# A change to a kernel

A Trainium2 kernel in raw Bass. Each change is traced through the code before it is run; then its result is given, and at the end why.

## The inputs

From the reference program:

~~~python
kernel_name = 'mk_flamingo_gated_d1_seqx_r2_4460f4'
~~~

The reference program's inputs, by name, type and shape:

~~~text
x: float32 [4, 1024, 512]
ctx_1024: float32 [4, 1024, 512]
g_xattn: float32 [1]
g_ffn: float32 [1]
L0_ffn_w_gate: float32 [1536, 512]
L0_ffn_w_up: float32 [1536, 512]
L0_ffn_w_down: float32 [512, 1536]
~~~

## The kernel

This version passes the check below.

~~~python
from contextlib import ExitStack
import concourse.bass as bass
import numpy as np
from concourse import mybir
ALU = mybir.AluOpType
ACT = mybir.ActivationFunctionType
AX = mybir.AxisListType
F32 = mybir.dt.float32
F32R = mybir.dt.float32r
F16 = mybir.dt.float16
I16 = mybir.dt.int16
U16 = mybir.dt.uint16
RMAX = bass.bass_isa.ReduceOp.max
B, T, H, NH, HD, I = 4, 1024, 512, 16, 32, 1536
N = B * T
NT = N // 128
OT = I // 128
CC = H // 128
NCH = N // 512
MAGIC = 12582912.0
QMAX = 32767.0
SCALE = float(np.float32(1.0) / np.sqrt(np.float32(HD)))
NQ = B * NH // 4
NHALF = 2 * NQ
LEAD = 3
class Program:
    def __init__(self, nc, ctx):
        self.nc, self.ctx = nc, ctx
        self.q = {e: [] for e in ("pe", "act", "dve", "pool", "sp")}
        self.sems, self.count = {}, {}
        self.seen = {e: {} for e in self.q}
    def sem(self, name):
        if name not in self.sems:
            self.sems[name] = self.ctx.enter_context(self.nc.semaphore(name))
            self.count[name] = 0
        return self.sems[name]
    def wait(self, eng, waits):
        for t in waits:
            if t is None:
                continue
            name, value = t
            if self.seen[eng].get(name, 0) >= value:
                continue
            self.seen[eng][name] = value
            s = self.sems[name]
            self.q[eng].append(lambda e, s=s, value=value: e.wait_ge(s, value))
    def op(self, eng, fn, waits, sig=True):
        self.wait(eng, waits)
        if not sig:
            self.q[eng].append(fn)
            return None
        name = "s_" + eng
        s = self.sem(name)
        self.count[name] += 1
        self.q[eng].append(lambda e: fn(e).then_inc(s, 1))
        return (name, self.count[name])
    def dma(self, key, out, in_, *waits, eng="sp"):
        self.wait(eng, waits)
        s = self.sem("d_" + key)
        self.count["d_" + key] += 16
        self.q[eng].append(lambda e: e.dma_start(out, in_).then_inc(s, 16))
        return ("d_" + key, self.count["d_" + key])
    def barrier(self):
        now = [(n, v) for n, v in self.count.items()]
        for e in self.q:
            self.wait(e, now)
    def mm(self, o, l, r, start, stop, *w, sig=False, skip=False):
        return self.op("pe", lambda e: e.matmul(o, l, r, start=start, stop=stop, skip_group_check=skip), w, sig)
    def tr(self, o, i, ident, *w, sig=False):
        return self.op("pe", lambda e: e.transpose(o, i, ident), w, sig)
    def act(self, o, i, f, *w, scale=1.0, bias=0.0):
        return self.op("act", lambda e: e.activation(o, i, f, bias=bias, scale=scale), w)
    def tt(self, eng, o, a, b, op, *w, sig=True):
        return self.op(eng, lambda e: e.tensor_tensor(o, a, b, op), w, sig)
    def ts(self, eng, o, a, s1, s2, op0, op1, *w, sig=True):
        if op1 is None:
            return self.op(eng, lambda e: e.tensor_scalar(o, a, s1, None, op0), w, sig)
        return self.op(eng, lambda e: e.tensor_scalar(o, a, s1, s2, op0, op1), w, sig)
    def stt(self, o, a, s, b, op0, op1, *w):
        return self.op("dve", lambda e: e.scalar_tensor_tensor(o, a, s, b, op0, op1), w)
    def maxabs(self, o, i, *w):
        return self.op("dve", lambda e: e.tensor_reduce(o, i, AX.X, ALU.max, apply_absolute_value=True), w)
    def rowmax(self, o, i, *w):
        return self.op("dve", lambda e: e.tensor_reduce(o, i, AX.X, ALU.max), w)
    def rowmin(self, o, i, *w):
        return self.op("dve", lambda e: e.tensor_reduce(o, i, AX.X, ALU.min), w)
    def product_max(self, o, a, b, acc, *w):
        return self.op("dve", lambda e: e.tensor_tensor_reduce(out=o, in0=a, in1=b, scale=1.0, scalar=0.0, op0=ALU.mult,
                                                               op1=ALU.max, accum_out=acc), w)
    def recip(self, o, i, *w):
        return self.op("dve", lambda e: e.reciprocal(o, i), w)
    def copy(self, eng, o, i, *w):
        return self.op(eng, lambda e: e.tensor_copy(o, i), w)
    def fill(self, eng, o, v, *w):
        return self.op(eng, lambda e: e.memset(o, v), w)
class Arena:
    def __init__(self, nc):
        self.nc, self.at, self.end = nc, (nc.sbuf_base + 63) // 64 * 64, nc.sbuf_usable_end // 64 * 64
    def __call__(self, name, shape, dt):
        size = int(np.prod(shape[1:])) * {F32: 4, F32R: 4, F16: 2, I16: 2, U16: 2}[dt]
        t = self.nc.alloc_sbuf_tensor_at(name, shape, dt, offset=self.at)
        self.at += (size + 63) // 64 * 64
        assert self.at <= self.end, (name, self.at, self.end)
        return t
def flamingo_block_kernel(nc, x, ctx_in, gx, gf, wg, wu, wd, cos_d, sin_d, id_d, bias_d, out):
    with ExitStack() as ctx:
        P = Program(nc, ctx)
        A = Arena(nc)
        build(nc, ctx, P, A, x, ctx_in, gx, gf, wg, wu, wd, cos_d, sin_d, id_d, bias_d, out)
        block = ctx.enter_context(nc.Block())
        @block.sync
        def _(e):
            for f in P.q["sp"]:
                f(e)
        @block.tensor
        def _(e):
            for f in P.q["pe"]:
                f(e)
        @block.vector
        def _(e):
            for f in P.q["dve"]:
                f(e)
        @block.scalar
        def _(e):
            for f in P.q["act"]:
                f(e)
        @block.gpsimd
        def _(e):
            for f in P.q["pool"]:
                f(e)
def build(nc, ctx, P, A, x, ctx_in, gx, gf, wg, wu, wd, cos_d, sin_d, id_d, bias_d, out):
    x2_d = nc.dram_tensor("x2_scratch", (N, H), F32).ap()
    gate_d = nc.dram_tensor("gate_scratch", (OT, 128, N), F32).ap()
    up_d = nc.dram_tensor("up_scratch", (OT, 128, N), F32).ap()
    wt_d = [[nc.dram_tensor(f"wt{m}{j}_scratch", (128, OT, H), F16).ap() for j in range(2)] for m in range(3)]
    xr = x.rearrange("b (i p) c -> b p i c", p=128)
    cr = ctx_in.rearrange("b (i p) c -> b p i c", p=128)
    x_rows = x.rearrange("b t c -> (b t) c")
    out_rows = out.rearrange("b t c -> (b t) c")
    x2r = x2_d.rearrange("(b i p) c -> b p i c", b=B, p=128)
    quad = [ctx.enter_context(nc.psum_tensor(f"quad{i}", [128, 1024], F32)) for i in range(4)]
    slotb = [quad[i // 2][:, 512 * (i % 2):512 * (i % 2) + 512] for i in range(4)]
    score = [quad[2][:, 0:512], quad[2][:, 512:1024]]
    num, den = quad[3][:, 0:512], quad[3][:, 512:1024]
    ident = A("ident", [128, 128], F32)
    gg = A("gg", [128, 2], F32)
    tg = A("tg", [128, 2], F32)
    half = A("half", [128, 8], F32)
    mv1 = A("mv1", [128, NT, 2], F32)
    mv2 = A("mv2", [128, NT, 2], F32)
    rs1 = A("rs1", [128, NT], F32)
    rs2 = A("rs2", [128, NT], F32)
    nwt = [A(f"nwt{i}", [128, 8], F32) for i in range(4)]
    ymax = A("ymax", [128, NT], F32)
    red = [A(f"red{i}", [128, 1], F32) for i in range(12)]
    qs = A("qs", [128, 24], F32)
    wmx = A("wmx", [128, 12], F32)
    mxt = A("mxt", [128, 48], F32)
    mxg = A("mxg", [128, 48], F32)
    start_of_phase = A.at
    t_id = P.dma("id", ident[:, :], id_d)
    P.dma("g", gg[:, 0:1], gx.rearrange("(a n) -> a n", a=1).to_broadcast([128, 1]))
    t_g = P.dma("g", gg[:, 1:2], gf.rearrange("(a n) -> a n", a=1).to_broadcast([128, 1]))
    t_tg = P.act(tg[:, :], gg[:, :], ACT.Tanh, t_g)
    t_half = P.fill("pool", half[:, :], -0.5)
    NXL, NWL, NWQ, NP = 4, 3, 2, 4
    cos = A("cos", [128, 8, HD], F32)
    sin = A("sin", [128, 8, HD], F32)
    biasr = A("biasr", [32, T], F32R)
    ones = A("ones", [128, HD], F32)
    xg = [A(f"xg{i}", [128, 8, 128], F32) for i in range(3)]
    cg = [A(f"cg{i}", [128, 8, 128], F32) for i in range(3)]
    xn = A("xn", [128, 8, 128], F32)
    t1 = [A(f"t1{i}", [128, 8, 128], F32) for i in range(2)]
    t2 = A("t2", [128, 8, 128], F32)
    hi = [A(f"hi{i}", [128, T], F32R) for i in range(2)]
    lo = [A(f"lo{i}", [128, T], F32R) for i in range(2)]
    QA = [A(f"QA{i}", [128, 2 * T], F32R) for i in range(4)]
    KA = [A(f"KA{i}", [128, 2 * T], F32R) for i in range(4)]
    Pb = [A(f"P{i}", [128, 4, 512], F32) for i in range(NP)]
    Ps = [A(f"Ps{i}", [128, 4, 512], F32) for i in range(2)]
    numT = A("numT", [128, 512], F32)
    denT = A("denT", [128, 512], F32)
    rdn = [A(f"rdn{i}", [128, 4, 4], F32) for i in range(2)]
    x2s = [A(f"x2s{i}", [128, 8, 128], F32) for i in range(2)]
    cm = [A(f"cm{i}", [128, 2, 16], F32) for i in range(2)]
    crow = [A(f"crow{i}", [16, 128], F32R) for i in range(2)]
    st1 = [A(f"st1{i}", [128, 6], F32) for i in range(2)]
    st2 = A("st2", [128, 8, 4, 6], F32)
    rmx = A("rmx", [128, 8, 4], F32)
    rmn = A("rmn", [128, 8, 4], F32)
    ya = [A(f"ya{i}", [128, 8], F32) for i in range(4)]
    wsc = A("wsc", [128, 12 * 16], F32)
    wrc = A("wrc", [128, 12 * 16], F32)
    x_and_w = A.at
    xl = [A(f"xl{i}", [128, H], F32) for i in range(NXL)]
    A.at = x_and_w
    wl = [A(f"wl{i}", [128, 512], F32) for i in range(NWL)]
    wq = [A(f"wq{i}", [128, 512], F32) for i in range(NWQ)]
    wh = [[A(f"wh{i}{j}", [128, 512], F16) for j in range(2)] for i in range(2)]
    end_of_attention = A.at
    P.dma("cs", cos[:, :, :], cos_d)
    t_cs = P.dma("cs", sin[:, :, :], sin_d)
    t_ones = P.fill("pool", ones[:, :], 1.0)
    slot_free = [None] * 4
    slot_at = [0]
    def slot():
        k = slot_at[0] % 4
        slot_at[0] += 1
        return k, slotb[k]
    rstd_done = [None]
    def rstd(mv, rs, a, last):
        s = slice(8 * a, 8 * a + 8)
        t = P.ts("dve", nwt[0][:, :], mv[:, s, 1], 1e-5, None, ALU.add, None, last, rstd_done[0])
        t0 = P.tt("pool", nwt[1][:, :], nwt[0][:, :], half[:, :], ALU.pow, t, t_half)
        t = P.tt("dve", nwt[2][:, :], nwt[1][:, :], nwt[1][:, :], ALU.mult, t0)
        t = P.tt("dve", nwt[3][:, :], nwt[2][:, :], nwt[0][:, :], ALU.mult, t)
        t = P.ts("dve", nwt[2][:, :], nwt[3][:, :], -0.5, 1.5, ALU.mult, ALU.add, t)
        t = P.tt("dve", rs[:, s], nwt[1][:, :], nwt[2][:, :], ALU.mult, t)
        rstd_done[0] = t
        return t
    xl_free = [None] * NXL
    st_free = [None, None]
    t_rs1 = [None] * B
    t_xl = {}
    def ln1_steps(first, last):
        a, z = 8 * first, 8 * last
        for n in range(a, z + 2):
            if n < z:
                k = n % NXL
                t_xl[n] = P.dma(f"xl{k}", xl[k][:, :], x_rows[128 * n:128 * n + 128, :], xl_free[k])
            if n >= a + 2:
                m = n - 2
                t = P.op("dve", lambda e, m=m: e.bn_stats(st1[m % 2][:, :], xl[m % NXL][:, :]), [t_xl[m], st_free[m % 2]])
                xl_free[m % NXL] = t
                st_free[m % 2] = P.op("dve", lambda e, m=m: e.bn_aggr(mv1[:, m, :], st1[m % 2][:, :]), [t])
                if m % 8 == 7:
                    t_rs1[m // 8] = rstd(mv1, rs1, m // 8, st_free[m % 2])
            yield
    wl_free = [None] * NWL
    wq_free = [None] * NWQ
    wh_free = [[None] * 2, [None] * 2]
    sc_free = [None]
    t_w = [[None] * 4 for _ in range(3)]
    n_w = [0]
    def w_tile(m, k):
        if m < 2:
            return (wg, wu)[m][128 * k:128 * k + 128, :]
        return wd[128 * (k // 3):128 * (k // 3) + 128, 512 * (k % 3):512 * (k % 3) + 512]
    def weight_steps(m):
        loaded, scaled = {}, {}
        def load(k):
            j = n_w[0] % NWL
            n_w[0] += 1
            loaded[k] = (j, P.dma(f"wl{j}", wl[j][:, :], w_tile(m, k), wl_free[j], eng="act"))
        def rounded(k):
            j, t = loaded[k]
            c = k % NWQ
            blk = wl[j][:, :].rearrange("p (b e) -> p b e", e=32)
            rb = wrc[:, 16 * k:16 * k + 16].unsqueeze(2).to_broadcast([128, 16, 32])
            sb = wsc[:, 16 * k:16 * k + 16].unsqueeze(2).to_broadcast([128, 16, 32])
            t = P.tt("dve", blk, blk, rb, ALU.mult, t, t_rc)
            t = P.ts("dve", wl[j][:, :], wl[j][:, :], MAGIC, MAGIC, ALU.add, ALU.subtract, t)
            t = P.tt("pool", wq[c][:, :].rearrange("p (b e) -> p b e", e=32), blk, sb, ALU.mult, t, t_sc, wq_free[c])
            wl_free[j] = t
            scaled[k] = t
            sc_free[0] = t
        def rest(n, h, s, ps, th):
            tl = P.tt("dve", wh[h][1][:, :], ps[:, 0:512], wh[h][0][:, :], ALU.subtract, th, wh_free[h][1])
            slot_free[s] = tl
            for i, tw in ((0, th), (1, tl)):
                if m < 2:
                    dst, src = wt_d[m][i][:, n, :], wh[h][i][:, :]
                else:
                    ct, pc = n // 3, n % 3
                    dst = wt_d[m][i][:, 4 * pc:4 * pc + 4, 128 * ct:128 * ct + 128]
                    src = wh[h][i][:, :].rearrange("p (a n) -> p a n", a=4)
                wh_free[h][i] = P.dma(f"wh{h}{i}", dst, src, tw)
            t_w[m] = wh_free[0] + wh_free[1]
        for k in range(14):
            if k < 12:
                load(k)
            if k >= 2:
                j, t = loaded[k - 2]
                t = P.maxabs(wsc[:, 16 * (k - 2):16 * (k - 2) + 16], wl[j][:, :].rearrange("p (b e) -> p b e", e=32), t, sc_free[0])
                wl_free[j] = t
            yield
        t = P.ts("dve", wsc[:, :], wsc[:, :], 1.0 / 7.0, 1e-12, ALU.mult, ALU.max, t)
        t_rc = P.recip(wrc[:, :], wsc[:, :], t, sc_free[0])
        t_mx = P.rowmax(wmx[:, 4 * m:4 * m + 1], wsc[:, :], t)
        yield
        t_mx = P.op("pool", lambda e: e.partition_all_reduce(wmx[:, 4 * m + 1:4 * m + 2], wmx[:, 4 * m:4 * m + 1], 128, RMAX), [t_mx])
        load(0)
        yield
        load(1)
        yield
        t = P.ts("dve", wmx[:, 4 * m + 2:4 * m + 3], wmx[:, 4 * m + 1:4 * m + 2], 1.0 / 256.0, None, ALU.mult, None, t_mx)
        t = P.recip(wmx[:, 4 * m + 3:4 * m + 4], wmx[:, 4 * m + 2:4 * m + 3], t)
        t_sc = P.ts("dve", wsc[:, :], wsc[:, :], wmx[:, 4 * m + 3:4 * m + 4], None, ALU.mult, None, t)
        for k in range(14):
            if k + 2 < 12:
                load(k + 2)
            late = []
            if k >= 2:
                n = k - 2
                c, h = n % NWQ, n % 2
                s, ps = slot()
                for a in range(4):
                    tp = P.tr(ps[:, 128 * a:128 * a + 128], wq[c][:, 128 * a:128 * a + 128], ident[:, :],
                              scaled[n], slot_free[s], t_id, sig=a == 3)
                wq_free[c] = tp
                th = P.act(wh[h][0][:, :], ps[:, 0:512], ACT.Copy, tp, wh_free[h][0])
                late.append(lambda: rest(n, h, s, ps, th))
            if k < 12:
                late.append(lambda: rounded(k))
            yield lambda: [f() for f in late]
    t_load = [None] * NQ
    xg_free = [None] * 3
    cg_free = [None] * 3
    t_rope = [[None, None] for _ in range(NQ)]
    xn_free = [None]
    t1_free = [None, None]
    t2_free = [None]
    hi_free = [None, None]
    def load_quad(p):
        b, g, k = p // 4, p % 4, p % 3
        c = slice(128 * g, 128 * g + 128)
        tb = P.dma(f"cg{k}", cg[k][:, :, :], cr[b, :, :, c], cg_free[k])
        ta = P.dma(f"xg{k}", xg[k][:, :, :], xr[b, :, :, c], xg_free[k])
        t_load[p] = (ta, tb)
    def normalize(p):
        b, k = p // 4, p % 3
        for i in range(8):
            n = 8 * b + i
            t = P.ts("dve", xn[:, i, :], xg[k][:, i, :], mv1[:, n, 0:1], rs1[:, n:n + 1], ALU.subtract, ALU.mult,
                     t_load[p][0], t_rs1[b], xn_free[0])
        return t
    def rope(p, w, ts_):
        src = cg[p % 3] if w else xn
        v = src[:, :, :].rearrange("p i (h d) -> p i h d", d=HD)
        o1 = t1[w][:, :, :].rearrange("p i (h d) -> p i h d", d=HD)
        o2 = t2[:, :, :].rearrange("p i (h d) -> p i h d", d=HD)
        cb = cos[:, :, :].unsqueeze(2).to_broadcast([128, 8, 4, HD])
        sb = sin[:, :, :].unsqueeze(2).to_broadcast([128, 8, 4, HD])
        ta = P.tt("pool", o1, v, cb, ALU.mult, ts_, t_cs, t1_free[w])
        yield
        P.tt("pool", o2[:, :, :, 0:16], v[:, :, :, 16:32], sb[:, :, :, 0:16], ALU.mult, t2_free[0])
        tb = P.tt("pool", o2[:, :, :, 16:32], v[:, :, :, 0:16], sb[:, :, :, 16:32], ALU.mult)
        yield
        t = P.tt("pool", t1[w][:, :, :], t1[w][:, :, :], t2[:, :, :], ALU.add, ta, tb)
        t2_free[0] = t
        if w == 0:
            xn_free[0] = tb
        t_rope[p][w] = t
        yield
    t_hl = [[None, None] for _ in range(NQ)]
    def transposed(p, w, half):
        s, ps = slot()
        for i in range(4):
            tp = P.tr(ps[:, 128 * i:128 * i + 128], t1[w][:, 4 * half + i, :], ident[:, :], t_rope[p][w], slot_free[s], t_id, sig=i == 3)
        if half:
            t1_free[w] = tp
        c = slice(512 * half, 512 * half + 512)
        th = P.act(hi[w][:, c], ps, ACT.Copy, tp, hi_free[w])
        def later():
            slot_free[s] = tl = P.tt("dve", lo[w][:, c], ps, hi[w][:, c], ALU.subtract, th, hi_free[w])
            t_hl[p][w] = (th, tl)
        return later
    buf_free = [None] * 4
    t_stack = [[None, None] for _ in range(NQ)]
    def stack(p):
        (qh, ql), (kh, kl) = t_hl[p]
        for j in range(2):
            k = 2 * (p % 2) + j
            h0 = 4 * (p % 4) + 2 * j
            for a in range(2):
                r = slice(32 * (2 * j + a), 32 * (2 * j + a) + 32)
                c = slice(a * T, a * T + T)
                for w, dst, rows in ((0, QA[k], ((hi, qh), (hi, qh), (lo, ql))), (1, KA[k], ((hi, kh), (lo, kl), (hi, kh)))):
                    for n, (src, ts_) in enumerate(rows):
                        P.dma(f"st{k}", dst[32 * n:32 * n + 32, c].bitcast(F32), src[w][r, :].bitcast(F32), ts_, buf_free[k])
            for i in range(2):
                t = P.dma(f"st{k}", KA[k][96 + i:97 + i, :].bitcast(F32).rearrange("a (h t) -> a h t", h=2),
                          biasr[16 * i + h0:16 * i + h0 + 2, :].bitcast(F32), t_bias, *t_aux[k])
            t_stack[p][j] = t
        for w in range(2):
            hi_free[w] = t_stack[p][1]
    cm_free = [None, None]
    crow_free = [None, None]
    t_max = [None] * NHALF
    t_c = [None] * NHALF
    def max_step(H, n):
        p, qc, c, h, qt = H // 2, H % 2, n % 2, n // 2 % 4, n // 8
        j, a = h // 2, h % 2
        k = 2 * (p % 2) + j
        q0 = a * T + 512 * qc + 128 * qt
        sl, ps = slot()
        tp = P.mm(ps, QA[k][0:98, q0:q0 + 128], KA[k][0:98, a * T + 512 * c:a * T + 512 * c + 512], True, True,
                  slot_free[sl], t_stack[p][j], *t_aux[k], sig=True)
        t = P.rowmax(cm[H % 2][:, c, 4 * h + qt:4 * h + qt + 1], ps, tp, cm_free[H % 2])
        slot_free[sl] = t
        if n == 31:
            t = P.tt("dve", cm[H % 2][:, 0, :], cm[H % 2][:, 0, :], cm[H % 2][:, 1, :], ALU.max, t)
        t_max[H] = t
    def row_of_maxima(H):
        p, qc, k = H // 2, H % 2, H % 2
        sl, ps = slot()
        tp = P.mm(ps[0:16, 0:128], cm[k][:, 0, :], ident[:, :], True, True, slot_free[sl], t_max[H], t_id, sig=True)
        cm_free[k] = tp
        t = P.act(crow[k][:, :], ps[0:16, 0:128], ACT.Copy, tp, crow_free[k], scale=-1.0)
        slot_free[sl] = t
        for j in range(2):
            u = 2 * (p % 2) + j
            for a in range(2):
                q0 = a * T + 512 * qc
                t_c[H] = P.dma(f"crow{k}", QA[u][98:99, q0:q0 + 512].bitcast(F32).rearrange("a (n q) -> a n q", q=128),
                               crow[k][8 * j + 4 * a:8 * j + 4 * a + 4, :].bitcast(F32), t, t_max[H])
        crow_free[k] = t_c[H]
    S_free = [None, None]
    P_free = [()] * NP
    n_step = [0]
    t_sum = {}
    Ps_free = [None, None]
    def scores(H, kt, h, pb):
        p, qc, j, a = H // 2, H % 2, h // 2, h % 2
        k = 2 * (p % 2) + j
        tp = P.mm(score[a], KA[k][0:99, a * T + 128 * kt:a * T + 128 * kt + 128],
                  QA[k][0:99, a * T + 512 * qc:a * T + 512 * qc + 512], True, True, S_free[a], t_c[H], sig=True)
        t = P.act(Pb[pb][:, h, :], score[a], ACT.Exp, tp, *P_free[pb], scale=SCALE)
        S_free[a] = t
        if qc == 1 and kt == 7:
            buf_free[k] = tp
        return t
    def pair_sum(H, n, b0, b1, t0, t1_):
        t_sum[(H, n)] = P.tt("pool", Ps[n % 2][:, :, :], Pb[b0][:, :, :], Pb[b1][:, :, :], ALU.add, t0, t1_, Ps_free[n % 2])
        for k in (b0, b1):
            P_free[k] = P_free[k] + (t_sum[(H, n)],)
    num_free, den_free, t_num = [None], [None], [None]
    numT_free, denT_free = [None], [None]
    t_numT, t_denT = {}, {}
    def pv_step(H, kt, pb, te):
        p, qc = H // 2, H % 2
        for h in range(4):
            tp = P.mm(num[32 * h:32 * h + 32, :], cg[p % 3][:, kt, 32 * h:32 * h + 32], Pb[pb][:, h, :], kt == 0, kt == 7,
                      num_free[0], te, t_load[p][1], sig=h == 3)
        P_free[pb] = P_free[pb] + (tp,)
        t_num[0] = tp
    def den_step(H, kt, pb, te):
        p, qc = H // 2, H % 2
        if kt % 2 == 1 and kt > 1:
            n = (kt - 3) // 2
            for h in range(4):
                td = P.mm(den[32 * h:32 * h + 32, :], ones[:, :], Ps[n % 2][:, h, :], n == 0, False,
                          den_free[0], t_sum[(H, n)], t_ones, sig=h == 3)
            Ps_free[n % 2] = td
        if kt >= 6:
            for h in range(4):
                tp = P.mm(den[32 * h:32 * h + 32, :], ones[:, :], Pb[pb][:, h, :], False, kt == 7, sig=h == 3)
            P_free[pb] = (tp,)
        if kt == 7:
            if qc == 1:
                cg_free[p % 3] = tp
            num_free[0] = t_numT[H] = P.act(numT[:, :], num, ACT.Copy, t_num[0], numT_free[0])
            den_free[0] = t_denT[H] = P.act(denT[:, :], den, ACT.Copy, tp, denT_free[0])
    x2s_free = [(), ()]
    rdn_free = [None, None]
    t_x2 = {}
    t_store = [None] * NQ
    t_rdn = [None, None]
    def post_den(H):
        qc = H % 2
        sl, ps = slot()
        for i in range(4):
            tp = P.tr(ps[:, 128 * i:128 * i + 128], denT[:, 128 * i:128 * i + 128], ident[:, :], slot_free[sl], t_denT[H], sig=i == 3)
        denT_free[0] = tp
        def later():
            d = ps.rearrange("p (i c) -> p i c", c=128)
            slot_free[sl] = t = P.recip(rdn[qc][:, :, :], d[:, :, 0::32], tp, rdn_free[qc])
            t_rdn[qc] = P.ts("dve", rdn[qc][:, :, :], rdn[qc][:, :, :], tg[:, 0:1], None, ALU.mult, None, t, t_tg)
        return later
    def post_num(H):
        p, qc = H // 2, H % 2
        b, g, k = p // 4, p % 4, p % 3
        y = x2s[p % 2][:, 4 * qc:4 * qc + 4, :]
        sl, ps = slot()
        for i in range(4):
            tp = P.tr(ps[:, 128 * i:128 * i + 128], numT[:, 128 * i:128 * i + 128], ident[:, :], slot_free[sl], t_numT[H], sig=i == 3)
        numT_free[0] = tp
        def later():
            v = ps.rearrange("p (i h d) -> p i h d", i=4, d=HD)
            t = P.tt("dve", y.rearrange("p i (h d) -> p i h d", d=HD), v,
                     rdn[qc][:, :, :].unsqueeze(3).to_broadcast([128, 4, 4, HD]), ALU.mult, tp, t_rdn[qc], *x2s_free[p % 2])
            slot_free[sl] = t
            rdn_free[qc] = t
            t_x2[H] = P.tt("pool", y, y, xg[k][:, 4 * qc:4 * qc + 4, :], ALU.add, t)
            if qc == 1:
                xg_free[k] = t_x2[H]
                t_store[p] = P.dma(f"x2s{p % 2}", x2r[b, :, :, 128 * g:128 * g + 128], x2s[p % 2][:, :, :], t_x2[H - 1], t_x2[H])
        return later
    st2_free = [None]
    t_st2 = [None]
    def post_stats(p, part):
        g, y = p % 4, x2s[p % 2]
        if part < 2:
            for i in range(4 * part, 4 * part + 4):
                t = P.op("dve", lambda e, i=i: e.bn_stats(st2[:, i, g, :], y[:, i, :]), [t_x2[2 * p], t_x2[2 * p + 1], st2_free[0]])
        elif part == 2:
            t = P.rowmax(rmx[:, :, g], y[:, :, :], t_x2[2 * p + 1], st2_free[0])
        else:
            t = P.rowmin(rmn[:, :, g], y[:, :, :], t_x2[2 * p + 1], st2_free[0])
            x2s_free[p % 2] = (t, t_store[p])
        t_st2[0] = t
    t_ym = [None]
    ya_free = [None]
    def ln2(b):
        s = slice(8 * b, 8 * b + 8)
        for i in range(8):
            t = P.op("dve", lambda e, i=i: e.bn_aggr(mv2[:, 8 * b + i, :], st2[:, i, :, :].rearrange("p g s -> p (g s)")), [t_st2[0]])
        ta = P.rowmax(ya[0][:, :], rmx[:, :, :], t_st2[0], ya_free[0])
        tb = P.rowmin(ya[1][:, :], rmn[:, :, :], t_st2[0])
        st2_free[0] = tb
        tr = rstd(mv2, rs2, b, t)
        t = P.tt("dve", ya[2][:, :], ya[0][:, :], mv2[:, s, 0], ALU.subtract, ta, t)
        t = P.tt("dve", ya[3][:, :], mv2[:, s, 0], ya[1][:, :], ALU.subtract, tb)
        t = P.tt("dve", ya[0][:, :], ya[2][:, :], ya[3][:, :], ALU.max, t)
        t = P.tt("dve", ymax[:, s], ya[0][:, :], rs2[:, s], ALU.mult, t, tr)
        ya_free[0] = t
        t_ym[0] = t
    def side():
        for i in range(NWL):
            wl_free[i] = xl_free[i]
        wq_free[0] = xl_free[NWL]
        for m in range(3):
            yield from weight_steps(m)
    def prepare(p):
        yield from rope(p, 1, t_load[p][1])
        yield from rope(p, 0, normalize(p))
    load_quad(0)
    for _ in rope(0, 1, t_load[0][1]):
        pass
    for _ in ln1_steps(0, 1):
        pass
    for _ in rope(0, 0, normalize(0)):
        pass
    load_quad(1)
    load_quad(2)
    t = P.dma("bias", Pb[NP - 1][0:32, 0:2, :].rearrange("p a n -> p (a n)"), bias_d)
    t_bias = P.copy("dve", biasr[:, :], Pb[NP - 1][0:32, 0:2, :].rearrange("p a n -> p (a n)"), t)
    P_free[NP - 1] = (t_bias,)
    t_aux = []
    for i in range(4):
        t_aux.append([P.fill("dve", QA[i][96:128, :].bitcast(F32), 1.0), P.fill("dve", KA[i][96:128, :].bitcast(F32), 1.0)])
    for i in range(4):
        transposed(0, 1 - i // 2, i % 2)()
    stack(0)
    for _ in prepare(1):
        pass
    jobs = [ln1_steps(1, B), side()]
    def side_step():
        while jobs:
            try:
                return next(jobs[0])
            except StopIteration:
                jobs.pop(0)
    def finish(f):
        if f is not None:
            f()
    prev = None
    pending = []
    for g in range(-8 - LEAD, 8 * NHALF + 10):
        hf, s = g // 8, g % 8
        m = g + 8 + LEAD
        p, qc = hf // 2, hf % 2
        inside = 0 <= hf < NHALF
        if hf >= 0 and qc == 0 and s == 4 and 3 <= p + 2 < NQ:
            load_quad(p + 2)
        if hf >= 0 and qc == 0 and s == 6 and p + 2 < NQ:
            while t_rs1[(p + 2) // 4] is None:
                finish(side_step())
            pending.append(prepare(p + 2))
        if pending and next(pending[0], True):
            pending.pop(0)
        if g == -5:
            for i in range(4):
                transposed(1, 1 - i // 2, i % 2)()
            stack(1)
        if hf >= 0 and qc == 0 and s == 0 and 0 < p < NQ - 1:
            stack(p + 1)
        hm, im = m // 8, m % 8
        maxima = 0 <= hm < NHALF
        if maxima:
            max_step(hm, 4 * im)
        if inside:
            pb = n_step[0] % NP
            n_step[0] += 1
            te = [scores(hf, s, 0, pb), scores(hf, s, 1, pb)]
        if maxima:
            max_step(hm, 4 * im + 1)
        if im == 1 and 1 <= hm <= NHALF:
            row_of_maxima(hm - 1)
        if prev is not None:
            pv_step(*prev)
        if maxima:
            max_step(hm, 4 * im + 2)
        if inside:
            te += [scores(hf, s, 2, pb), scores(hf, s, 3, pb)]
        later = None
        if hf >= 0 and qc == 1 and s >= 4 and p + 2 < NQ:
            later = transposed(p + 2, 1 - (s - 4) // 2, s % 2)
        elif s == 2 and 1 <= hf <= NHALF:
            later = post_den(hf - 1)
        elif s == 3 and 1 <= hf <= NHALF:
            later = post_num(hf - 1)
        elif hf >= 0:
            later = side_step()
        if maxima:
            max_step(hm, 4 * im + 3)
        finish(later)
        if prev is not None:
            den_step(*prev)
        if inside:
            P_free[pb] = ()
            if s in (1, 3, 5):
                pair_sum(hf, s // 2, prev[2], pb, prev[3], te[3])
            prev = (hf, s, pb, te[3])
        else:
            prev = None
        if qc == 0 and 1 <= p <= NQ and s in (4, 5, 6, 7):
            post_stats(p - 1, s - 4)
        if qc == 1 and s == 0 and 1 <= p <= NQ and p % 4 == 0:
            ln2(p // 4 - 1)
    while jobs:
        finish(side_step())
    gq_at = A.end - 2 * OT * N
    gq = nc.alloc_sbuf_tensor_at("gq", [128, OT, N], I16, offset=gq_at)
    Wg = [nc.alloc_sbuf_tensor_at(f"Wg{i}", [128, OT, H], F16, offset=A.end - (2 - i) * 2 * OT * H) for i in range(2)]
    A.at = start_of_phase
    x_hi = A("x_hi", [128, CC, N], F16)
    x_lo = A("x_lo", [128, CC, N], F16)
    NEV, GW = 3, 1024
    ev = [A(f"ev{i}", [128, GW], F32) for i in range(NEV)]
    after_x = A.at
    NXF = 4
    xf = [A(f"xf{i}", [128, H], F32) for i in range(NXF)]
    assert A.at <= gq_at
    n_red, n_qs = [0], [0]
    def scalar():
        k = n_qs[0]
        n_qs[0] += 1
        return qs[:, k:k + 1]
    def global_max(src, *w):
        a, b = red[2 * n_red[0]], red[2 * n_red[0] + 1]
        n_red[0] += 1
        t = P.rowmax(a[:, :], src, *w)
        t = P.op("pool", lambda e: e.partition_all_reduce(b[:, :], a[:, :], 128, RMAX), [t])
        return b, t
    def quant_scale(b, f, t, *w):
        s, r = scalar(), scalar()
        if f is None:
            t = P.ts("dve", s, b[:, :], 1.0 / QMAX, 1e-12, ALU.mult, ALU.max, t)
            t = P.recip(r, s, t)
            return s, r, t
        v, r0 = scalar(), scalar()
        t = P.ts("dve", v, b[:, :], f, 1.0 / QMAX, ALU.mult, ALU.mult, t, *w)
        t = P.ts("dve", s, v, 1e-12, None, ALU.max, None, t)
        t = P.recip(r0, s, t)
        t = P.tt("dve", r, r0, f, ALU.mult, t)
        return s, r, t
    end = [(n, v) for n, v in P.count.items()]
    for i in range(2):
        t_wg = P.dma("Wg", Wg[i][:, :, :], wt_d[0][i], *end)
    b0, t = global_max(ymax[:, :], t_ym[0])
    sx, rx, t_sx = quant_scale(b0, None, t)
    fg = scalar()
    fu = scalar()
    P.tt("dve", fg, sx, wmx[:, 2:3], ALU.mult, t_sx)
    t_f = P.tt("dve", fu, sx, wmx[:, 6:7], ALU.mult)
    xf_free = [None] * NXF
    t_xf = {}
    t_xt = {}
    t_x = [None] * NT
    xq_free = [None, None]
    def load_x(n):
        k = n % NXF
        t_xf[n] = P.dma(f"xf{k}", xf[k][:, :], x2_d[128 * n:128 * n + 128, :], xf_free[k], *end)
    def quant_x(n):
        k = n % NXF
        t = P.ts("dve", xf[k][:, :], xf[k][:, :], mv2[:, n, 0:1], rs2[:, n:n + 1], ALU.subtract, ALU.mult, t_xf[n])
        t_xt[n] = P.ts("dve", xf[k][:, :], xf[k][:, :], rx, MAGIC, ALU.mult, ALU.add, t, t_sx)
    def split_x(n):
        k = n % NXF
        z = n % 2
        ps = quad[3][:, 512 * z:512 * z + 512]
        for a in range(4):
            tp = P.tr(ps[:, 128 * a:128 * a + 128], xf[k][:, 128 * a:128 * a + 128], ident[:, :], t_xt[n], xq_free[z], *end, sig=a == 3)
        xf_free[k] = tp
        src = ps.rearrange("p (a n) -> p a n", a=4)
        c = slice(128 * n, 128 * n + 128)
        th = P.act(x_hi[:, :, c], src, ACT.Copy, tp, bias=-MAGIC)
        tl = P.stt(x_lo[:, :, c], src, MAGIC, x_hi[:, :, c], ALU.subtract, ALU.subtract, th)
        xq_free[z] = tl
        t_x[n] = tl
    q_free = [None] * 4
    ev_free = [()] * NEV
    n_ev = [0]
    def project(W, tw, wslot, ot, cp, dst_d, nq):
        z, e = n_ev[0] % nq, n_ev[0] % NEV
        n_ev[0] += 1
        for h in range(2):
            c0 = 1024 * cp + 512 * h
            mms = [(W[0], x_hi, c) for c in range(CC)] + [(W[0], x_lo, c) for c in range(CC)] + [(W[1], x_hi, c) for c in range(CC)]
            for n, (w_, x_, c) in enumerate(mms):
                tp = P.mm(quad[z][:, 512 * h:512 * h + 512], w_[:, wslot, 128 * c:128 * c + 128], x_[:, c, c0:c0 + 512],
                          n == 0, n == 11, q_free[z], tw, t_x[c0 // 128 + 3], sig=n == 11)
        t = P.act(ev[e][:, :], quad[z][:, :], ACT.Copy, tp, *ev_free[e])
        q_free[z] = t
        m = P.maxabs(mxt[:, 4 * ot + cp:4 * ot + cp + 1], ev[e][:, :], t)
        d = P.dma(f"ev{e}", dst_d[ot, :, 1024 * cp:1024 * cp + 1024], ev[e][:, :], t)
        ev_free[e] = (m, d)
        return tp, m, d
    for n in range(10):
        if n < 8:
            load_x(n)
        if 1 <= n < 9:
            quant_x(n - 1)
        if n >= 2:
            split_x(n - 2)
    t_gd, t_ud = {}, {}
    for cp in range(4):
        for ot in range(OT):
            _, m, t_gd[(ot, cp)] = project(Wg, t_wg, ot, ot, cp, gate_d, 3)
            if cp < 3:
                n = 8 * cp + 8 + ot
                if ot < 8:
                    load_x(n)
                if 1 <= ot < 9:
                    quant_x(n - 1)
                if 2 <= ot < 10:
                    split_x(n - 2)
    q_free[3] = xq_free[1]
    gate_done = m
    bg, t = global_max(mxt[:, :], m)
    sg, rg, t_sg = quant_scale(bg, fg, t, t_f)
    A.at = after_x
    NGT, NSG = 3, 2
    Wu = [[A(f"Wu{i}{j}", [128, 1, H], F16) for j in range(2)] for i in range(2)]
    gt = [A(f"gt{i}", [128, GW], F32) for i in range(NGT)]
    sgm = [A(f"sgm{i}", [128, GW], F32) for i in range(NSG)]
    sgq = [A(f"sgq{i}", [128, GW], U16) for i in range(NSG)]
    gab = A("gab", [128, GW], I16)
    assert A.at <= gq_at, (A.at, gq_at)
    gt_free = [None] * NGT
    sgm_free = [None] * NSG
    sgq_free = [None] * NSG
    gab_free = [None]
    t_gt, t_gq = {}, {}
    f2 = scalar()
    t_f2 = P.ts("dve", f2, sg, 1.0 / 65536.0, None, ALU.mult, None, t_sg)
    def view(n):
        return gq[:, n // 4, GW * (n % 4):GW * (n % 4) + GW]
    def load_gate(n):
        k = n % NGT
        t_gt[n] = P.dma(f"gt{k}", gt[k][:, :], gate_d[n // 4, :, GW * (n % 4):GW * (n % 4) + GW],
                        gt_free[k], t_gd[(n // 4, n % 4)], gate_done)
    def sigmoid(n, *w):
        k = n % NSG
        t = P.act(sgm[k][:, :], view(n), ACT.Sigmoid, t_gq[n], sgm_free[k], t_sg, scale=sg)
        t = P.ts("dve", sgq[k][:, :], sgm[k][:, :], 65536.0, 65535.0, ALU.mult, ALU.min, t, sgq_free[k])
        sgm_free[k] = t
        return t
    def gate_a(n):
        k = n % NSG
        t_gq[n] = P.act(view(n), gt[n % NGT][:, :], ACT.Copy, t_gt[n], t_sg, scale=rg)
        gt_free[n % NGT] = t_gq[n]
        ts_ = sigmoid(n)
        t = P.stt(gab[:, :], view(n), -1.0, view(n), ALU.mult, ALU.max, t_gq[n], gab_free[0])
        t = P.product_max(sgm[k][:, :], gab[:, :], sgq[k][:, :], mxg[:, n:n + 1], t, ts_)
        gab_free[0] = t
        sgm_free[k] = t
        sgq_free[k] = t
        return t
    def gate_b(n, r2, t_r2):
        k = n % NSG
        t = sigmoid(n)
        t = P.stt(view(n), sgq[k][:, :], r2, view(n), ALU.mult, ALU.mult, t, t_r2)
        sgq_free[k] = t
        t_gq[n] = t
    Wu_free = [gate_done, gate_done]
    t_wu = [None, None]
    def load_wu(ot):
        k = ot % 2
        for i in range(2):
            t_wu[k] = P.dma(f"Wu{k}", Wu[k][i][:, 0, :], wt_d[1][i][:, ot, :], Wu_free[k], xf_free[0], xf_free[1], xf_free[2], xf_free[3])
    load_wu(0)
    load_gate(0)
    load_gate(1)
    step = 0
    for ot in range(OT):
        if ot + 1 < OT:
            load_wu(ot + 1)
        for cp in range(4):
            tp, m, t_ud[(ot, cp)] = project(Wu[ot % 2], t_wu[ot % 2], 0, ot, cp, up_d, 4)
            for n in (2 * step, 2 * step + 1):
                if n < 48:
                    if n + 2 < 48:
                        load_gate(n + 2)
                    ta = gate_a(n)
                else:
                    if n == 48:
                        b2, t = global_max(mxg[:, :], ta)
                        s2, r2, t_r2 = quant_scale(b2, f2, t, t_f2)
                    gate_b(n - 48, r2, t_r2)
            step += 1
        Wu_free[ot % 2] = tp
    up_mm = tp
    bu, t = global_max(mxt[:, :], m)
    su, ru, t_su = quant_scale(bu, fu, t, t_f)
    end = [(n, v) for n, v in P.count.items()]
    A.at = start_of_phase
    NUF, NUQ = 4, 2
    Wd = [A(f"Wd{i}", [128, OT, H], F16) for i in range(2)]
    uf = [A(f"uf{i}", [128, GW], F32) for i in range(NUF)]
    uq = [A(f"uq{i}", [128, GW], I16) for i in range(NUQ)]
    pab = [A(f"pab{i}", [128, GW], I16) for i in range(2)]
    pr = A("pr", [128, GW], F32)
    oh = [A(f"oh{i}", [128, OT, 512], F16) for i in range(2)]
    ol_ = [A(f"ol{i}", [128, OT, 512], F16) for i in range(2)]
    oq = [A(f"oq{i}", [128, 512], I16) for i in range(2)]
    NXR = 3
    xr2 = [A(f"xr2{i}", [128, H], F32) for i in range(NXR)]
    assert A.at <= gq_at, (A.at, gq_at)
    uf_free = [None] * NUF
    uq_free = [None] * NUQ
    pab_free = [None] * 2
    t_uf = {}
    n_uf = [0]
    def load_up(key, ot, sl, w):
        k = n_uf[0] % NUF
        n_uf[0] += 1
        t_uf[key] = (k, P.dma(f"uf{k}", uf[k][:, 0:w], up_d[ot, :, sl], uf_free[k], *end))
    def load_product(n):
        load_up(n, n // 4, slice(GW * (n % 4), GW * (n % 4) + GW), GW)
    for n in range(NUF - 1):
        load_product(n)
    for i in range(2):
        t_wd = P.dma("Wd", Wd[i][:, :, :], wt_d[2][i], *end)
    pr_free = None
    for n in range(48):
        if n + NUF - 1 < 48:
            load_product(n + NUF - 1)
        k, t = t_uf[n]
        t = P.act(uq[n % NUQ][:, :], uf[k][:, :], ACT.Abs, t, t_su, uq_free[n % NUQ], *end, scale=ru)
        uf_free[k] = t
        tg_ = P.stt(pab[n % 2][:, :], view(n), -1.0, view(n), ALU.mult, ALU.max, pab_free[n % 2], *end)
        t = P.product_max(pr[:, :], uq[n % NUQ][:, :], pab[n % 2][:, :], mxt[:, n:n + 1], t, tg_)
        uq_free[n % NUQ] = t
        pab_free[n % 2] = t
    o_free = [None] * 2
    oq_free = [None] * 2
    xr_free = [None] * NXR
    t_o, t_xr = {}, {}
    def load_o(ch, ot):
        load_up((ch, ot), ot, slice(512 * ch, 512 * ch + 512), 512)
    todo = [(ch, ot) for ch in range(NCH) for ot in range(OT)]
    for n in range(NUF - 1):
        load_o(*todo[n])
    bo, t = global_max(mxt[:, :], t)
    fo = scalar()
    t_fo = P.tt("dve", fo, s2, su, ALU.mult)
    so, ro, t_so = quant_scale(bo, fo, t, t_fo)
    fin = scalar()
    t_fin = P.ts("dve", fin, so, wmx[:, 10:11], tg[:, 1:2], ALU.mult, ALU.mult, t_so)
    def make_o(n):
        ch, ot = todo[n]
        if n + NUF - 1 < len(todo):
            load_o(*todo[n + NUF - 1])
        k, t = t_uf[(ch, ot)]
        c = ch % 2
        t = P.act(uq[n % NUQ][:, 0:512], uf[k][:, 0:512], ACT.Copy, t, uq_free[n % NUQ], scale=ru)
        uf_free[k] = t
        t = P.stt(oq[n % 2][:, :], uq[n % NUQ][:, 0:512], ro, gq[:, ot, 512 * ch:512 * ch + 512], ALU.mult, ALU.mult, t, t_so, oq_free[n % 2])
        uq_free[n % NUQ] = t
        t = P.act(oh[c][:, ot, :], oq[n % 2][:, :], ACT.Copy, t, o_free[c])
        t = P.tt("dve", ol_[c][:, ot, :], oq[n % 2][:, :], oh[c][:, ot, :], ALU.subtract, t, o_free[c])
        oq_free[n % 2] = t
        t_o[(ch, ot)] = t
    def load_xr(n):
        k = n % NXR
        t_xr[n] = P.dma(f"xr2{k}", xr2[k][:, :], x2_d[128 * n:128 * n + 128, :], xr_free[k], *end)
    d_free = [None] * 8
    def down(ch, i):
        n = 4 * ch + i
        k, z, xb = ch % 2, n % 8, n % NXR
        ps = quad[z // 2][:, 512 * (z % 2):512 * (z % 2) + 512]
        sl = slice(128 * i, 128 * i + 128)
        m = 0
        for ot in range(OT):
            for l, r in ((oh, 0), (ol_, 0), (oh, 1)):
                tp = P.mm(ps, l[k][:, ot, sl], Wd[r][:, ot, :], m == 0, m == 3 * OT - 1,
                          d_free[z], t_wd, t_o[(ch, ot)], sig=m == 3 * OT - 1)
                m += 1
        t = P.stt(xr2[xb][:, :], ps, fin, xr2[xb][:, :], ALU.mult, ALU.add, tp, t_xr[n], t_fin)
        d_free[z] = t
        xr_free[xb] = P.dma(f"out{xb}", out_rows[128 * n:128 * n + 128, :], xr2[xb][:, :], t)
        if i == 3:
            o_free[k] = tp
    load_xr(0)
    for n in range(OT):
        make_o(n)
    for ch in range(NCH):
        for i in range(4):
            if 4 * ch + i + 1 < NT:
                load_xr(4 * ch + i + 1)
            if ch + 1 < NCH:
                for n in range(OT * (ch + 1) + 3 * i, OT * (ch + 1) + 3 * i + 3):
                    make_o(n)
            down(ch, i)
    P.wait("sp", [(n, v) for n, v in P.count.items() if n.startswith("d_")])
_INS = ['x', 'ctx_1024', 'g_xattn', 'g_ffn', 'L0_ffn_w_gate', 'L0_ffn_w_up', 'L0_ffn_w_down']
def constants():
    inv = (1.0 / np.float32(10000.0) ** (np.arange(0, HD, 2, dtype=np.float32) / np.float32(HD))).astype(np.float32)
    ang = np.outer(np.arange(T, dtype=np.float32), inv).astype(np.float32)
    ang = np.concatenate([ang, ang], axis=-1).astype(np.float64)
    cos, sin = np.cos(ang).astype(np.float32), np.sin(ang).astype(np.float32)
    sin[:, :HD // 2] *= -1
    tab = lambda a: np.ascontiguousarray(a.reshape(8, 128, HD).transpose(1, 0, 2))
    slope = 2.0 ** (-8.0 * np.arange(1, NH + 1) / NH)
    row = slope.astype(np.float32).astype(np.float64)[:, None] * (np.arange(T) - (T - 1))[None, :] / SCALE
    part = lambda a: (a.astype(np.float32).view(np.uint32) & np.uint32(0xFFFFF000)).view(np.float32)
    top = part(row)
    rest = part(row - top)
    return {"cos": tab(cos), "sin": tab(sin), "ident": np.eye(128, dtype=np.float32),
            "alibi": np.concatenate([top, rest], axis=0)}
def kernel(**inputs):
    import numpy as _np
    import concourse.bacc as _bacc
    from concourse import mybir as _mybir
    from concourse.bass_utils import run_bass_kernel_spmd as _run
    nc = _bacc.Bacc("TRN2", target_bir_lowering=False, num_devices=1)
    arrays, args = {}, []
    given = {n: _np.ascontiguousarray(inputs[n]) for n in _INS}
    for name, a in {**given, **constants()}.items():
        arrays[f"in_{name}_dram"] = a
        args.append(nc.dram_tensor(f"in_{name}_dram", a.shape, _mybir.dt.from_np(a.dtype), kind="ExternalInput").ap())
    args.append(nc.dram_tensor("out_0_dram", (B, T, H), _mybir.dt.float32, kind="ExternalOutput").ap())
    flamingo_block_kernel(nc, *args)
    r = _run(nc, [arrays], core_ids=[0])
    return r.results[0]["out_0_dram"]
~~~

## The check

Each version is built for the chip and then run in the instruction-level simulator with its race detector on. The run must end, and the outputs must be finite and agree with the reference within bounds. A version can fail by a data race, a semaphore race, a deadlock, NaN or inf, wrong values, a read of memory that it has not written, or a refusal by the build. The simulator fills memory that was never written with NaN and refuses most reads of bytes that still belong to an earlier tile. The race detector takes semaphore waits and drains, with what follows from them, as order. Queue order serves between TensorE's matmuls and transposes, except in the row-tile case below; on another engine it does not order a compute instruction's write after an earlier compute instruction's read, whatever the distance. It also counts as data races, when nothing orders them, two engines on one PSUM bank and 32-partition quadrant, reads included; two matmuls from different row tiles of one tiling mode into one bank and quadrant; and two Pool instructions in which different Q7 cores both read or both write the same 16 partitions, the cores being counted from each operand's start partition. A wait on an engine's compute instruction covers its earlier compute instructions. Most reads of SBUF or PSUM bytes last written under another tensor's name are refused, padding included.

## Change 1, to the kernel above

~~~diff
--- before.py
+++ after.py
@@ -213,12 +213,14 @@
         s = slice(8 * a, 8 * a + 8)
         t = P.ts("dve", nwt[0][:, :], mv[:, s, 1], 1e-5, None, ALU.add, None, last, rstd_done[0])
         t0 = P.tt("pool", nwt[1][:, :], nwt[0][:, :], half[:, :], ALU.pow, t, t_half)
+        yield
+        yield
         t = P.tt("dve", nwt[2][:, :], nwt[1][:, :], nwt[1][:, :], ALU.mult, t0)
         t = P.tt("dve", nwt[3][:, :], nwt[2][:, :], nwt[0][:, :], ALU.mult, t)
+        yield
         t = P.ts("dve", nwt[2][:, :], nwt[3][:, :], -0.5, 1.5, ALU.mult, ALU.add, t)
-        t = P.tt("dve", rs[:, s], nwt[1][:, :], nwt[2][:, :], ALU.mult, t)
-        rstd_done[0] = t
-        return t
+        rstd_done[0] = P.tt("dve", rs[:, s], nwt[1][:, :], nwt[2][:, :], ALU.mult, t)
+        return rstd_done[0]
     xl_free = [None] * NXL
     st_free = [None, None]
     t_rs1 = [None] * B
@@ -235,7 +237,7 @@
                 xl_free[m % NXL] = t
                 st_free[m % 2] = P.op("dve", lambda e, m=m: e.bn_aggr(mv1[:, m, :], st1[m % 2][:, :]), [t])
                 if m % 8 == 7:
-                    t_rs1[m // 8] = rstd(mv1, rs1, m // 8, st_free[m % 2])
+                    t_rs1[m // 8] = yield from rstd(mv1, rs1, m // 8, st_free[m % 2])
             yield
     wl_free = [None] * NWL
     wq_free = [None] * NWQ
@@ -321,16 +323,16 @@
     xn_free = [None]
     t1_free = [None, None]
     t2_free = [None]
-    hi_free = [None, None]
+    hi_free = [(), ()]
     def load_quad(p):
         b, g, k = p // 4, p % 4, p % 3
         c = slice(128 * g, 128 * g + 128)
         tb = P.dma(f"cg{k}", cg[k][:, :, :], cr[b, :, :, c], cg_free[k])
         ta = P.dma(f"xg{k}", xg[k][:, :, :], xr[b, :, :, c], xg_free[k])
         t_load[p] = (ta, tb)
-    def normalize(p):
+    def normalize(p, first, last):
         b, k = p // 4, p % 3
-        for i in range(8):
+        for i in range(first, last):
             n = 8 * b + i
             t = P.ts("dve", xn[:, i, :], xg[k][:, i, :], mv1[:, n, 0:1], rs1[:, n:n + 1], ALU.subtract, ALU.mult,
                      t_load[p][0], t_rs1[b], xn_free[0])
@@ -361,9 +363,9 @@
         if half:
             t1_free[w] = tp
         c = slice(512 * half, 512 * half + 512)
-        th = P.act(hi[w][:, c], ps, ACT.Copy, tp, hi_free[w])
+        th = P.act(hi[w][:, c], ps, ACT.Copy, tp, *hi_free[w])
         def later():
-            slot_free[s] = tl = P.tt("dve", lo[w][:, c], ps, hi[w][:, c], ALU.subtract, th, hi_free[w])
+            slot_free[s] = tl = P.tt("dve", lo[w][:, c], ps, hi[w][:, c], ALU.subtract, th, *hi_free[w])
             t_hl[p][w] = (th, tl)
         return later
     buf_free = [None] * 4
@@ -384,7 +386,7 @@
                           biasr[16 * i + h0:16 * i + h0 + 2, :].bitcast(F32), t_bias, *t_aux[k])
             t_stack[p][j] = t
         for w in range(2):
-            hi_free[w] = t_stack[p][1]
+            hi_free[w] = t_stack[p]
     cm_free = [None, None]
     crow_free = [None, None]
     t_max = [None] * NHALF
@@ -514,18 +516,20 @@
     ya_free = [None]
     def ln2(b):
         s = slice(8 * b, 8 * b + 8)
+        ta = P.rowmax(ya[0][:, :], rmx[:, :, :], t_st2[0], ya_free[0])
+        tb = P.rowmin(ya[1][:, :], rmn[:, :, :], t_st2[0])
         for i in range(8):
             t = P.op("dve", lambda e, i=i: e.bn_aggr(mv2[:, 8 * b + i, :], st2[:, i, :, :].rearrange("p g s -> p (g s)")), [t_st2[0]])
-        ta = P.rowmax(ya[0][:, :], rmx[:, :, :], t_st2[0], ya_free[0])
-        tb = P.rowmin(ya[1][:, :], rmn[:, :, :], t_st2[0])
-        st2_free[0] = tb
-        tr = rstd(mv2, rs2, b, t)
+        st2_free[0] = t
+        yield
+        tr = yield from rstd(mv2, rs2, b, t)
         t = P.tt("dve", ya[2][:, :], ya[0][:, :], mv2[:, s, 0], ALU.subtract, ta, t)
         t = P.tt("dve", ya[3][:, :], mv2[:, s, 0], ya[1][:, :], ALU.subtract, tb)
         t = P.tt("dve", ya[0][:, :], ya[2][:, :], ya[3][:, :], ALU.max, t)
         t = P.tt("dve", ymax[:, s], ya[0][:, :], rs2[:, s], ALU.mult, t, tr)
         ya_free[0] = t
         t_ym[0] = t
+        yield
     def side():
         for i in range(NWL):
             wl_free[i] = xl_free[i]
@@ -533,14 +537,16 @@
         for m in range(3):
             yield from weight_steps(m)
     def prepare(p):
-        yield from rope(p, 1, t_load[p][1])
-        yield from rope(p, 0, normalize(p))
+        for i, _ in enumerate(rope(p, 1, t_load[p][1])):
+            t = normalize(p, 3 * i, min(3 * i + 3, 8))
+            yield
+        yield from rope(p, 0, t)
     load_quad(0)
     for _ in rope(0, 1, t_load[0][1]):
         pass
     for _ in ln1_steps(0, 1):
         pass
-    for _ in rope(0, 0, normalize(0)):
+    for _ in rope(0, 0, normalize(0, 0, 8)):
         pass
     load_quad(1)
     load_quad(2)
@@ -565,27 +571,17 @@
     def finish(f):
         if f is not None:
             f()
-    prev = None
+    prev, later = None, None
     pending = []
     for g in range(-8 - LEAD, 8 * NHALF + 10):
         hf, s = g // 8, g % 8
         m = g + 8 + LEAD
         p, qc = hf // 2, hf % 2
         inside = 0 <= hf < NHALF
-        if hf >= 0 and qc == 0 and s == 4 and 3 <= p + 2 < NQ:
-            load_quad(p + 2)
-        if hf >= 0 and qc == 0 and s == 6 and p + 2 < NQ:
-            while t_rs1[(p + 2) // 4] is None:
-                finish(side_step())
-            pending.append(prepare(p + 2))
-        if pending and next(pending[0], True):
-            pending.pop(0)
         if g == -5:
             for i in range(4):
                 transposed(1, 1 - i // 2, i % 2)()
             stack(1)
-        if hf >= 0 and qc == 0 and s == 0 and 0 < p < NQ - 1:
-            stack(p + 1)
         hm, im = m // 8, m % 8
         maxima = 0 <= hm < NHALF
         if maxima:
@@ -596,6 +592,18 @@
             te = [scores(hf, s, 0, pb), scores(hf, s, 1, pb)]
         if maxima:
             max_step(hm, 4 * im + 1)
+        finish(later)
+        if hf >= 0 and qc == 0 and s == 4 and 3 <= p + 2 < NQ:
+            load_quad(p + 2)
+        if hf >= 0 and qc == 0 and s == 6 and p + 2 < NQ:
+            while t_rs1[(p + 2) // 4] is None:
+                finish(side_step())
+            pending.append(prepare(p + 2))
+        for task in list(pending):
+            if next(task, task) is task:
+                pending.remove(task)
+        if hf >= 0 and qc == 0 and s == 0 and 0 < p < NQ - 1:
+            stack(p + 1)
         if im == 1 and 1 <= hm <= NHALF:
             row_of_maxima(hm - 1)
         if prev is not None:
@@ -615,7 +623,6 @@
             later = side_step()
         if maxima:
             max_step(hm, 4 * im + 3)
-        finish(later)
         if prev is not None:
             den_step(*prev)
         if inside:
@@ -628,9 +635,13 @@
         if qc == 0 and 1 <= p <= NQ and s in (4, 5, 6, 7):
             post_stats(p - 1, s - 4)
         if qc == 1 and s == 0 and 1 <= p <= NQ and p % 4 == 0:
-            ln2(p // 4 - 1)
+            pending.append(ln2(p // 4 - 1))
+    finish(later)
     while jobs:
         finish(side_step())
+    for task in pending:
+        for _ in task:
+            pass
     gq_at = A.end - 2 * OT * N
     gq = nc.alloc_sbuf_tensor_at("gq", [128, OT, N], I16, offset=gq_at)
     Wg = [nc.alloc_sbuf_tensor_at(f"Wg{i}", [128, OT, H], F16, offset=A.end - (2 - i) * 2 * OT * H) for i in range(2)]
~~~

### Trace

1. The hunks, in order.
- `rstd` becomes a generator with three yields; it touches nwt[0..3], rs and rstd_done.
- `ln1_steps` uses `yield from rstd`, which touches t_rs1.
- `hi_free` becomes tuples; `normalize` takes a range over xn.
- `transposed` unpacks `*hi_free[w]`; `stack` sets it to the whole list `t_stack[p]`, so two semaphores d_st{k}.
- `ln2` becomes a generator. Rowmax and rowmin move ahead of bn_aggr, and st2_free is the last aggr token.
- `prepare` interleaves normalize pieces with the context rope.
- In the main loop, `finish(later)` moves to the next iteration, after max_step 0, scores 0 and 1, and max_step 1. load_quad, pending and stack follow it. All pending tasks advance each iteration.
- ln2 goes to `pending`, and the tail drains `later`, jobs and pending.

2. Deadlock in general. Every wait uses a token returned by an already emitted op, and each queue replays emission order. The emission order is therefore a topological order of all waits. Moving calls cannot make a cycle; it can make a token stale or None. The rest is a search for stale tokens.

3. rstd and nwt. Can two rstd generators interleave in nwt? ln1_steps(1, 4) has 26 plain yields plus 3·3, which is 35. Side steps run at hf 0 (8), at hf 1 s 0–1 (2), then 6 per even half and 2 per odd half. Through hf 8 that is 10 + 24 + 6 = 40. The first ln2 is appended at hf 9 s 0, when ln1 is exhausted. Successive ln2 tasks are 64 iterations apart and last 6 calls. The first op of each waits for rstd_done. Nothing shares nwt, so the question closes on the count.

4. Inside rstd, the mult waits for t0 (Pool pow). The later `ts` and final `tt` each wait for the preceding DVE token, and the final nwt[1] read follows t0, which DVE has already waited for. Other DVE ops between the yields write other buffers.

5. Is t_rs1 ready? `while t_rs1[...] is None: finish(side_step())` remains, and it now runs after `finish(later)`. At p=2 it asks for b=1. Tile 15 is handled at the 10th ln1 step plus three yields, long past. The DVE wait on t_rs1[b] in normalize is kept.

6. Slots. `slot()` cycles through four, and a deferred `later` sets slot_free late. Is slot k handed out before that? In iteration g, slot k goes to transposed, post or side. Then max_step 4im+3 takes k+1, and the next iteration's max_step 0 and 1 take k+2 and k+3. `finish(later)` then sets slot_free[k]. The next request, k again, comes from row_of_maxima or max_step 2, both after finish. The distance is exactly enough. At the edges, g=-5 calls `transposed(...)()` at once and no `later` exists while hf<0. Late in the loop maxima stop, so fewer slots are taken. Bank ownership stays serial: th on ACT waits for tp, tl on DVE waits for th, and the next PE write waits for tl.

7. Weight closures. `late` captures the generator's n, h, s, ps, th by variable. Could they change before finish? The generator advances only in side_step, and each such call, the `while` ones included, follows `finish(later)`. `load(k + 2)` reuses the wl buffer of tile k-1; its wl_free comes from `rounded(k-1)` in the previous `late`, which is already run. `scaled[n]` and `wh_free` are likewise set two steps earlier.

8. post_den and post_num. post_den(H) is issued at s=2 and its later runs at s=3, giving t_rdn. post_num is issued at s=3 afterwards, and its later runs at s=4, reading t_rdn and setting t_x2[H], xg_free and t_store. load_quad(p+2) at s=4 needs xg_free[(p-1)%3] from H=2p-1; load_quad is now placed after `finish(later)`, so the token is current. post_stats(p-1, 0) sits at the end of iteration s=4 and finds both t_x2 entries. x2s_free is set at s=7 with t_store present. cg_free was set by den_step at s=0.

9. stack(p+1) at s=0. The last transposed (s=7 of the previous half) completes t_hl in this iteration's finish, and stack comes later in the same iteration. Does it wait for readers of QA and KA? buf_free[k] for the other parity was set at hf 2p-1, kt 7. The scores and maxima now emitted before stack use p's parity: at g=16p, m=16p+11, so hm=2p+1. Maxima for p+1 begin at g=16p+5, when t_stack[p+1] exists. KA rows 96–97 follow the same tokens.

10. hi_free. `t_stack[p]` is a complete two-token list when assigned, and both values are unpacked by `*`. DMAs on st0 and st1 both read hi and lo, so the list covers more than before. The Trainium skill's DMA page warns that two DMAs in flight on one semaphore can meet an early wait. Here each token is the total after all the group's DMAs. The next group on that key waits for t_hl of a later quad, produced after ACT and DVE passed these waits. No foreign increment can satisfy it.

11. prepare. Rope yields three times, so the ranges are 0–3, 3–6 and `min(9, 8)` gives 6–8. xn writes wait for xn_free, the prior quad's last Pool read. Rope(p,1) reads cg, not xn. `t` is the last DVE normalize, and a wait on it covers the earlier ones. The calls run at s=6, 7, then 0, 1, 2, 3. t_rope[1] is set at the third call and t_rope[0] at the sixth (s=3), before transposed at s=4 and s=6. Both hold.

12. ln2. It is appended at the end of s=0 and first advanced at s=1. t_st2 is then the rowmin of part 3, which covers the bn_stats before it. ta and tb precede the aggrs on DVE, so `st2_free[0] = t` covers all readers of st2, rmx and rmn. The next post_stats comes a half later. The ya reads carry ta, tb and t, and the overwrite of ya[0] waits for the reads.

13. Pending removal. `next(task, task) is task` is true only at exhaustion, since the yields give None; iterating over `list(pending)` makes removal safe.

14. Tail. The loop ends at g=265 (hf 33, s 1). The last ln2 is appended at g=264 and advanced once at 265. The drain after the jobs runs the rest, setting t_ym, before `end` is taken and before global_max(ymax). quant_x's reads of rs2 and mv2 follow the xf DMA, whose SP waits include s_dve from `end`. Any side `later` of g=265 would be finished before the jobs loop.

15. Weighing. No stale or missing token was found; no operand, shape or space changed. The riskiest new access is the PSUM slot held across an iteration boundary, closed by `finish(later)` standing before row_of_maxima and max_step 2, exactly three slots on. The next riskiest is load_quad's refill of xg, closed by its place after that finish. The forecast is a pass.

Verdict before the run: it passes the check (chance of passing: 93 in 100).

### Result

The version passed the check.

## Why change 1 passed

A near version failed with a data race:

~~~text
RaceCondition: Single-core race (core 0)
READ(xg0_82) without proper synchronization with prior op WRITE(xg0_82) that updates d_xg0 to 32, but this READ only waited on d_xg0 >= 16. The prior op is SDMA packets on HWDGE queue of SP (qSPDynamicHW) engines 0,1,2,3,4,5,6,7,8,9,10,11,12,13,14,15 (#127 on engine 0).
Prior Instruction I-342 :  SP DMACopy out=[dt.float32@xg0_82_set:[[1024, 128], [128, 8], [1, 128]]] in=[dt.float32@in_x_dram_set+384:[[512, 128], [65536, 8], [1, 128]]] queue=qSPDynamicHW mode=Copy oob_is_err=True cce_op=AluOpType.bypass single_packet=False ant_dge_precooked=True  update:S[d_xg0]+=16
[cut]
~~~

From that version to this one:

~~~diff
--- before.py
+++ after.py
@@ -579,13 +579,4 @@
         p, qc = hf // 2, hf % 2
         inside = 0 <= hf < NHALF
-        if hf >= 0 and qc == 0 and s == 4 and 3 <= p + 2 < NQ:
-            load_quad(p + 2)
-        if hf >= 0 and qc == 0 and s == 6 and p + 2 < NQ:
-            while t_rs1[(p + 2) // 4] is None:
-                finish(side_step())
-            pending.append(prepare(p + 2))
-        for task in list(pending):
-            if next(task, task) is task:
-                pending.remove(task)
         if g == -5:
             for i in range(4):
@@ -603,4 +594,13 @@
             max_step(hm, 4 * im + 1)
         finish(later)
+        if hf >= 0 and qc == 0 and s == 4 and 3 <= p + 2 < NQ:
+            load_quad(p + 2)
+        if hf >= 0 and qc == 0 and s == 6 and p + 2 < NQ:
+            while t_rs1[(p + 2) // 4] is None:
+                finish(side_step())
+            pending.append(prepare(p + 2))
+        for task in list(pending):
+            if next(task, task) is task:
+                pending.remove(task)
         if hf >= 0 and qc == 0 and s == 0 and 0 < p < NQ - 1:
             stack(p + 1)
~~~

The easiest place to break is the xg refill at s == 4. In the previous iteration `post_num(hf - 1)` only issued its transposes. Its `later`, run by `finish(later)`, emits the Pool add that reads `xg[k]` and sets `xg_free[k] = t_x2[H]`. `load_quad(p + 2)` then takes that token, because `(p + 2) % 3 == (p - 1) % 3`. This version calls `finish(later)` first.

The near version had the `load_quad` call at the top of the iteration. At p = 1 it issued quad 3's load while `xg_free[0]` was still None, so nothing made SP wait for the last read of quad 0.

The message fits. The write has offset +384 (g = 3, b = 0) and raises d_xg0 to 32, while the read had waited only for 16, quad 0's load. The reading instruction is cut; it is likely the Pool add of `post_num(1)`, emitted after the refill. Moving the block below `finish(later)` is the whole difference.

The deciding rule comes from the code and the message: a token must be published before the refill takes it. In the original kernel `finish(later)` ran in the same iteration that issued the transposes, so the token existed before the next s == 4. The chip was not run.

The trace in hindsight. The forecast was right. Step 8 decided it: it saw that `load_quad` "is now placed after `finish(later)`, so the token is current", which is exactly what the near version lacks. Step 15 named this refill only second, after the PSUM slot of step 6. Recounted: 35 ln1 steps against 40 side steps, 64 iterations between ln2 tasks, and prepare's six calls ending at s = 3. The pass settles the doubts about the held slot, the weight closures and the ln2 drain for the simulator only. No step rested on left-out lines.

To carry over. When deferred work that publishes a buffer-free token is moved into the next iteration, check that every refill taking that token is emitted after the deferred call, starting with the first reuse, where a stale token is None and adds no wait.
